# A change to a kernel

A Trainium2 kernel in raw Bass. Each change is traced through the code before it is run; then its result is given, and at the end why.

## The inputs

From the reference program:

~~~python
kernel_name = 'mk_vit_tower_postln_d1_tok_img768_r4_3446f7'
~~~

The reference program's inputs, by name, type and shape:

~~~text
x: float32 [64, 3, 128, 128]
L0_tok_patch_w: float32 [192, 3, 16, 16]
L0_tok_patch_b: float32 [192]
L0_tok_ln_g: float32 [192]
L0_tok_ln_b: float32 [192]
L0_tok_qkv_w: float32 [192, 576]
L0_tok_qkv_b: float32 [576]
L0_tok_proj_w: float32 [192, 192]
L0_tok_proj_b: float32 [192]
L0_tok_ff1_w: float32 [192, 768]
L0_tok_ff1_b: float32 [768]
L0_tok_ff2_w: float32 [768, 192]
L0_tok_ff2_b: float32 [192]
L0_attn_w_qkv: float32 [192, 576]
L0_attn_b_qkv: float32 [576]
L0_attn_w_proj: float32 [192, 192]
L0_attn_b_proj: float32 [192]
L0_ffn_Wg: float32 [3, 192]
L0_ffn_W1: float32 [3, 192, 768]
L0_ffn_b1: float32 [3, 768]
L0_ffn_W2: float32 [3, 768, 192]
L0_ffn_b2: float32 [3, 192]
~~~

## The kernel

This version passes the check below. Parts that the changes do not touch are left out, as marked.

~~~python
from contextlib import ExitStack
import numpy as np
import concourse.bass as bass
from concourse import mybir
F32 = mybir.dt.float32
F32R = mybir.dt.float32r
BF16 = mybir.dt.bfloat16
F16 = mybir.dt.float16
I32 = mybir.dt.int32
ACT = mybir.ActivationFunctionType
ALU = mybir.AluOpType
AX = mybir.AxisListType
P = 128
IMGS, TOK = 64, 64
D, FF, NH, DH = 192, 768, 12, 16
FA, FB = 128, 64
TILE = 512
NT = IMGS * TOK // TILE
BLK = TILE // P
# ... lines 20 to 22 left out
NE = 3
# ... lines 24 to 31 left out
HP = NH // 2
HA = FA // DH
HBN = NH - HA
VW = 2 * DH + 2
def need(eng, sem, value):
    if isinstance(value, int) and value <= 0:
        return
    eng.wait_ge(sem, value)
def tiles(eng, body, last, peeled=1):
# ... lines 41 to 43 left out
    with eng.Fori(0, pairs) as i:
# ... lines 45 to 64 left out
class Memory:
# ... lines 66 to 77 left out
    def sem(self, name):
        self.semaphores.append(self.nc.alloc_semaphore(f"{self.stage}_{name}"))
        return self.semaphores[-1]
    def sems(self, name, n):
        return [self.sem(f"{name}{i}") for i in range(n)]
def patch_stage(nc, stored, patches, w_patch, rows, ident_d, state_out):
    OWN = 4
    with ExitStack() as ctx:
# ... lines 86 to 107 left out
        s_w, s_const = m.sem("w_loaded"), m.sem("const_loaded")
        s_wh, s_wl, s_pos, s_half = m.sem("w_hi"), m.sem("w_lo"), m.sem("pos_ready"), m.sem("half_ready")
        s_ld = m.sems("patches_loaded", 2)
        s_lo_pool = m.sem("patch_lo_pool")
        s_hi, s_lo, s_emb, s_y = m.sem("patch_hi"), m.sem("patch_lo"), m.sem("embedded"), m.sem("emb_read")
        s_st, s_ag, s_ve, s_rs, s_z, s_x0, s_dup = (m.sem(n) for n in
            ("stats", "aggr", "var_eps", "rstd", "centered", "x0_ready", "x0_dup"))
        s_tr, s_oh, s_ol = m.sem("transposed"), m.sem("out_hi"), m.sem("out_lo")
        s_st_out = stored
        with nc.Block() as block:
            @block.sync
            def _(sp):
# ... lines 120 to 124 left out
                def load(t, u):
# ... lines 126 to 130 left out
                    src = patches[t] if isinstance(t, int) else patches[bass.ds(t, 1)].squeeze(0)
                    sp.dma_start(raw[:, u], src).then_inc(s_ld[u], 16)
# ... lines 133 to 137 left out
            def _(pool):
# ... lines 139 to 150 left out
                def store(t, u):
                    pool.wait_ge(s_oh, 2 * t + 2)
                    pool.wait_ge(s_ol, 2 * t + 2)
                    dst = state_out[:, :, bass.ds(t * TILE, TILE)]
                    pool.dma_start(dst, out[:, u].bitcast(F32)).then_inc(s_st_out[u], 16)
# ... lines 156 to 167 left out
            def _(act):
                def split(t, u):
                    need(act, s_ld[u], 16 * ((t - u) // 2 + 1) if isinstance(t, int) else (t - u) * 8 + 16)
                    need(act, s_emb, BLK * (t - 1))
                    for c in range(0, PC, 2):
                        nc.scalar.copy(xh[:, u, c:c + 2], raw[:, u, c:c + 2]).then_inc(s_hi, 1)
                def duplicate(t):
                    act.wait_ge(s_x0, BLK * t + BLK)
                    need(act, s_tr, 2 * t)
                    nc.scalar.copy(x0[:, :, P + FB:], x0[:, :, P:P + FB]).then_inc(s_dup, 1)
                def finish(t, u):
                    act.wait_ge(s_tr, 2 * t + 2)
                    need(act, s_st_out[u], 8 * (t - u))
                    nc.scalar.copy(out[:, u, 0], tr[:, 0]).then_inc(s_oh, 1)
                    nc.scalar.copy(out[:, u, 2], tr[:, 1]).then_inc(s_oh, 1)
# ... lines 183 to 191 left out
                nc.scalar.copy(wh[:], wraw[:]).then_inc(s_wh, 1)
# ... lines 193 to 278 left out
def ff_stage(nc, stored, name, state_in, state_out, w_ff, b_ff, ident_d, residual, operands=None, experts=None):
    LAG, HB = 3, 4
    RING = 6
    with ExitStack() as ctx:
# ... lines 283 to 291 left out
        gh = m.sb("gh", [P, RING, TILE], F32R)
# ... lines 293 to 297 left out
        s_wh, s_wl, s_idl, s_id, s_bias = (m.sem(n) for n in ("w_hi", "w_lo", "ident_loaded", "ident_ready", "bias_loaded"))
        s_ld = m.sems("x_loaded", 2)
        s_hid, s_g, s_gh, s_gl, s_ff2 = (m.sem(n) for n in ("hidden", "gelu", "gelu_hi", "gelu_lo", "second_used"))
        s_oh, s_ol = m.sem("out_hi"), m.sem("out_lo")
        s_st = stored
        if operands:
            q, kbA, kbB, vb = operands
            s_zero = m.sem("zeroed")
        if experts:
# ... lines 307 to 310 left out
            s_er, s_eh, s_el, s_es, s_eb = (m.sem(n) for n in
# ... lines 312 to 326 left out
        with nc.Block() as block:
            @block.sync
            def _(sp):
# ... lines 330 to 343 left out
                def load_piece(t, u):
                    n, at, to = piece(t, u)
                    sp.wait_ge(s_el, t)
                    sp.dma_start(eraw[:, 0:n], w_exp[:, bass.ds(at, n)]).then_inc(s_er, 16)
                def store_piece(t, u):
# ... lines 349 to 352 left out
                    sp.wait_ge(s_el, t + 1)
# ... lines 354 to 368 left out
            def _(pool):
                if operands:
# ... lines 371 to 373 left out
                    nc.gpsimd.memset(vb[:].rearrange("p a b c d e -> p (a b c d e)").bitcast(F32), 0.0).then_inc(s_zero, 1)
                    pool.wait_ge(s_zero, 1)
                    for par in range(2):
                        ones = vb[TOK * par:TOK * par + TOK].rearrange("p a i k h w -> p (a i) k h w")
                        nc.gpsimd.memset(ones[:, :, 0::3, :, 2 * DH + par:2 * DH + par + 1], 1.0).then_inc(s_zero, 1)
                if experts:
                    nc.gpsimd.memset(el[0:1, 0:1].bitcast(F32), 0.0).then_inc(s_el, 1)
                    pool.wait_ge(s_el, 1)
                def store(t, u):
                    if with_piece(t):
# ... lines 384 to 386 left out
                        nc.gpsimd.tensor_tensor(el[:, 0:n], eraw[:, 0:n], eh[:, 0:n].bitcast(F32), ALU.subtract).then_inc(s_el, 1)
# ... lines 388 to 394 left out
            def _(act):
                for f in range(NC):
                    act.wait_ge(s_w[f], 16)
                    nc.scalar.copy(chunk(wh, f), chunk(wraw, f)).then_inc(s_wh, 1)
# ... lines 399 to 404 left out
                def body(t, u):
                    if isinstance(t, int) and t == NT:
                        return finish(t - 1, 1 - u)
                    for f in range(NC):
# ... lines 409 to 411 left out
                        nc.scalar.activation(g[:, n % HB], hid[n % HB][:], ACT.Gelu_apprx_tanh,
                                             bias=bias[:, f:f + 1]).then_inc(s_g, 1)
                        if f == LAG + 1 and not (isinstance(t, int) and t == 0):
                            finish(t - 1, 1 - u)
                        if f == NC - 1 and with_piece(t):
# ... lines 417 to 419 left out
                            nc.scalar.copy(eh[:, 0:n], eraw[:, 0:n]).then_inc(s_eh, 1)
                tiles(act, body, NT)
            @block.vector
            def _(dve):
# ... lines 424 to 438 left out
                def body(t, u):
                    if isinstance(t, int) and t == NT:
                        return finish(t - 1, 1 - u)
                    for f in range(NC):
                        n = (NC * u + f)
                        dve.wait_ge(s_g, NC * t + f + 1)
                        need(dve, s_ff2, NC * t + f + 1 - RING)
                        nc.vector.tensor_copy(gh[:, n % RING], g[:, n % HB]).then_inc(s_gh, 1)
                        dve.wait_ge(s_gh, NC * t + f + 1)
                        nc.vector.tensor_tensor(gl[:, n % RING], g[:, n % HB], gh[:, n % RING].bitcast(F32),
# ... lines 449 to 453 left out
            def _(pe):
                def second(t, u, f):
# ... lines 456 to 460 left out
                    h, l = gh[:, n % RING], gl[:, n % RING]
# ... lines 462 to 474 left out
                def body(t, u):
# ... lines 476 to 480 left out
                    for f in range(NC):
                        n = NC * u + f
                        need(pe, s_g, NC * t + f + 1 - HB)
# ... lines 484 to 492 left out
def att_stage(nc, stored, s_kp, name, state_in, state_res, w_att, cols_d, ident_d, state_out=None, rows_d=None, sel_d=None,
# ... lines 494 to 498 left out
    with ExitStack() as ctx:
# ... lines 500 to 508 left out
        q, kbA, kbB, vb = operands
        ks = m.sb("ks", [P, 2, 2, 2, TILE], F32R)
        vt = m.sb("vt", [P, 2, 3, D], BF16)
# ... lines 512 to 527 left out
        s_wl, s_wh, s_c0, s_c, s_id = (m.sem(n) for n in ("w_lo", "w_hi", "biases_loaded", "consts_loaded", "ident"))
        s_w = m.sems("w_loaded", 4)
        s_x, s_res = m.sems("x_loaded", 2), m.sems("res_loaded", 2)
        s_kb, s_pre = m.sems("k_placed", 2), m.sem("preloaded")
        s_qk, s_qkh, s_qkl = m.sem("qk"), m.sem("qk_hi"), m.sem("qk_lo")
        s_v, s_va, s_vr, s_vb2, s_vr2, s_vc, s_vpd, s_vpa = (m.sem(n) for n in
            ("v", "v_first", "v_rest", "v_second", "v_rest2", "v_third", "v_placed_dve", "v_placed_act"))
        s_sc, s_mx, s_sub, s_ex, s_eh, s_el = (m.sem(n) for n in ("scores", "max", "sub", "exp", "e_hi", "e_lo"))
        s_t, s_th, s_tl, s_pv, s_rc, s_nm, s_dup = (m.sem(n) for n in
            ("e_transposed", "et_hi", "et_lo", "pv", "recip", "normed", "o_dup"))
        s_ot, s_oth, s_otl, s_pj = m.sem("o_transposed"), m.sem("ot_hi"), m.sem("ot_lo"), m.sem("projected")
        s_oh, s_ol = m.sem("out_hi"), m.sem("out_lo")
        s_st = stored
        if normed:
            rows = m.sb("rows", [P, D], F32)
            sel = m.sb("sel", [P, 2], F32)
            y = m.sb("y", [P, D], F32)
            st = m.sb("st", [P, 6], F32)
            mv = m.sb("mv", [P, 2], F32)
            ve = m.sb("ve", [P, 1], F32)
            mark = m.sb("mark", [P, 1], F32)
            half = m.sb("half", [P, 1], F32)
            rstd = m.sb("rstd", [P, 1], F32)
            out = m.sb("out", [P, 2, D], F32)
            s_y, s_bs, s_ag, s_ve, s_rt, s_mm, s_half = (m.sem(n) for n in
                ("y", "stats", "aggr", "var_eps", "rstd", "mean", "half"))
            s_me = m.sem("means_out")
        else:
            out = m.sb("out", [P, 1, 3, TILE], F32R)
        def weights(at):
            return wh[:, 0, at:], wl[:, 0, at:], wh[:, 1, at:], wl[:, 1, at:]
        WK, WV, WO = weights(0), weights(4 * P), weights(WQ)
        cuts = (0, 2 * P, 4 * P, WQ, WQ + WP)
        WCH = len(cuts) - 1
        def part(w, k):
            return w[:, :, cuts[k]:cuts[k + 1]]
        wraw = m.sb("wraw", [P, 2, WQ + WP], F32)
        idraw = m.sb("idraw", [P, 2 * (D if normed else P)], F32)[:]
        def at_start(t):
            return isinstance(t, int) and t == 0
# ... lines 568 to 574 stand in the diff
            if j == 2 and not (isinstance(t, int) and t >= NT - 1):
                return t + 1, 1 - u, 0
            return None
        def out_of(t, j):
            if normed or j not in (0, 3):
                return None
# ... lines 581 to 589 stand in the diff
        with nc.Block() as block:
            @block.sync
            def _(sp):
                w_d = w_att.rearrange("p (a b) -> p a b", a=2)
                sp.dma_start(part(wraw, 0), part(w_d, 0)).then_inc(s_w[0], 16)
                sp.dma_start(x[:, 0].bitcast(F32), state_in[:, :, 0:TILE]).then_inc(s_x[0], 16)
                sp.dma_start(cols[:], cols_d).then_inc(s_c0, 16)
                for k in range(1, WCH):
                    sp.dma_start(part(wraw, k), part(w_d, k)).then_inc(s_w[k], 16)
                sp.dma_start(idraw, ident_d[0]).then_inc(s_c, 16)
                sp.dma_start(idf[:], ident_d[1]).then_inc(s_c, 16)
                if normed:
                    sp.dma_start(rows[:], rows_d).then_inc(s_c, 16)
                    sp.dma_start(sel[:], sel_d).then_inc(s_c, 16)
                sp.dma_start(x[:, 1].bitcast(F32), state_in[:, :, TILE:2 * TILE]).then_inc(s_x[1], 16)
                for to, src in preload:
                    sp.dma_start(to[:], src).then_inc(s_pre, 16)
                sp.dma_start(res[:, 0].bitcast(F32), state_res[:, :, 0:TILE]).then_inc(s_res[0], 16)
                def place(t, u, unit):
                    read, made = BLK * (t - 1) + 2 * unit + 2, 4 * t + 2
                    first = isinstance(t, int) and t == 0
                    if not isinstance(t, int):
                        read, made = sp.snap(read), sp.snap(made)
                    need(sp, s_sc, read)
                    sp.wait_ge(s_qkl, 1 if first else made)
                    for hd in range(HA):
# ... lines 616 to 626 stand in the diff
                        place(t + 1, 1 - u, 0)
                        place(t + 1, 1 - u, 1)
                        need(sp, s_pj, t * (4 if normed else 2))
                        sp.dma_start(res[:, 1 - u].bitcast(F32),
                                     state_res[:, :, bass.ds((t + 1) * TILE, TILE)]).then_inc(s_res[1 - u], 16)
                def load_x(t, u):
                    sp.wait_ge(s_v, 2 * (t - 1))
                    sp.dma_start(x[:, u].bitcast(F32), state_in[:, :, bass.ds(t * TILE, TILE)]).then_inc(s_x[u], 16)
                place(0, 0, 0)
                place(0, 0, 1)
                load_x(2, 0)
                body(0, 0)
                with sp.Fori(0, 2) as i:
                    for d in (1, 2):
                        load_x(2 * i + d + 2, d % 2)
                        body(2 * i + d, d % 2)
                load_x(7, 1)
                body(5, 1)
                body(6, 0)
                if preload:
                    sp.wait_ge(s_pre, 16 * len(preload))
# ... lines 648 to 654 stand in the diff
                def slot(t, u, j):
                    n = BLK * t + j
                    with_norm = normed and not (isinstance(n, int) and not 4 <= n < LASTS + 4)
                    if with_norm:
                        pool.wait_ge(s_ve, n - 3)
                        nc.gpsimd.tensor_tensor(rstd[:], ve[:], half[:], ALU.pow).then_inc(s_rt, 1)
                    if not (isinstance(t, int) and t >= NT):
# ... lines 662 to 667 stand in the diff
                    if j == 0 and out_of(t, j) is not None:
                        pool.wait_ge(s_oh, 2 * (t - 1))
                        pool.wait_ge(s_ol, 2 * (t - 1))
                        pool.dma_start(state_out[:, :, bass.ds((t - 2) * TILE, TILE)], out[:, 0].bitcast(F32)).then_inc(s_st[0], 16)
                tiles(pool, lambda t, u: [slot(t, u, j) for j in range(BLK)], NT, 2)
                if not normed:
                    slot(NT + 1, (NT + 1) % 2, 0)
                if normed:
                    pool.wait_ge(s_st[0], 16 * LASTS // 2)
                    pool.wait_ge(s_st[1], 16 * LASTS // 2)
                else:
                    pool.wait_ge(s_st[0], 16 * NT)
            @block.scalar
            def _(act):
                for k in range(WCH):
                    act.wait_ge(s_w[k], 16)
                    nc.scalar.copy(part(wh, k), part(wraw, k)).then_inc(s_wh, 1)
                act.wait_ge(s_c0, 16)
                def project(t, u, j):
                    act.wait_ge(s_qk, 4 * t + j + 1)
                    b = cols[:, j:j + 1]
                    if j < 2:
                        for unit in range(2):
                            need(act, s_kb[unit], placed(unit, t - 1))
                        nc.scalar.activation(ks[:, u, j, 0], projected(t, j)[:], ACT.Identity, bias=b).then_inc(s_qkh, 1)
                    else:
                        need(act, s_sc, BLK * (t - 1))
                        dst = q[:, u, 2 * (j - 2)].rearrange("p (s n) -> p s n", n=P)[:, :, 0:TOK]
                        src = projected(t, j)[:].rearrange("p (s n) -> p s n", n=TOK)
                        nc.scalar.activation(dst, src, ACT.Identity, bias=b).then_inc(s_qkh, 1)
                def value_first(t, u, v):
                    k = 2 * t + v
                    src = pv[:, 0:2 * D].rearrange("p (b d) -> p b d", b=2)
                    act.wait_ge(s_v, k + 1)
                    need(act, s_vpd, 2 * k)
                    need(act, s_vpa, 2 * k)
                    nc.scalar.copy(vt[:, :, 0], src).then_inc(s_va, 1)
                def value_second(t, u, v):
# ... lines 706 to 722 stand in the diff
                    if made is not None:
                        act.wait_ge(s_pj, made + 1)
                        if j == 3:
                            need(act, s_st[0], 16 * (t - 1))
                        a = 0 if j == 3 else 1
                        nc.scalar.activation(out[:, 0, 2 * a], pp[:], ACT.Identity, bias=cols[:, 6 + a:7 + a]).then_inc(s_oh, 1)
                    if not (isinstance(n, int) and not 3 <= n < LASTS + 3):
                        act.wait_ge(s_ot, n - 2)
                        ou = u if j == 3 else 1 - u
                        at = slice(P * ((j + 1) % 4), P * ((j + 1) % 4) + P)
                        need(act, s_pj, (4 * (t - 1) if normed else 2 * (t - 1)) if not (isinstance(n, int) and n < 8) else 0)
                        nc.scalar.activation(ot[:, ou, 0, at], po[:, 0:P], ACT.Identity, bias=cols[:, 4:5]).then_inc(s_oth, 1)
                        nc.scalar.activation(ot[:, ou, 2, at], po[:, P:2 * P], ACT.Identity, bias=cols[:, 5:6]).then_inc(s_oth, 1)
                    if not (isinstance(t, int) and t >= NT - 1):
                        project(t + 1, 1 - u, j)
                    of = value_of(t, u, j)
                    if of:
                        value_second(*of)
                    if not (isinstance(t, int) and t >= NT):
                        act.wait_ge(s_sub, n + 1)
                        need(act, s_el, n - 1)
                        nc.scalar.activation(ee[:, j % 2], es[:], ACT.Exp, scale=DH ** -0.5).then_inc(s_ex, 1)
                        act.wait_ge(s_ex, n + 1)
                        need(act, s_t, n - 1)
                        nc.scalar.copy(eh[:, j % 2], ee[:, j % 2]).then_inc(s_eh, 1)
                    if not (isinstance(n, int) and not 1 <= n < LASTS + 1):
                        act.wait_ge(s_t, n)
                        need(act, s_pv, n - 2)
                        nc.scalar.copy(et[:, (j + 1) % 2, 1], pt[:, 1, 0:SC]).then_inc(s_tl, 1)
                    if not (isinstance(n, int) and not 2 <= n < LASTS + 2):
                        act.wait_ge(s_nm, 2 * (n - 1))
                        nc.scalar.copy(o[:, D:], o[:, FA:D]).then_inc(s_dup, 1)
                    if of:
                        value_third(*of)
                    if not (isinstance(t, int) and t >= NT - 1) and j % 2:
                        value_first(t + 1, 1 - u, j // 2)
                for j in range(BLK):
                    project(0, 0, j)
                act.wait_ge(s_c, 64 if normed else 32)
                nc.scalar.copy(idr[:].rearrange("p a b -> p (a b)"), idraw).then_inc(s_id, 1)
                nc.scalar.copy(idh[:], idf[:]).then_inc(s_id, 1)
                for v in range(2):
# ... lines 765 to 770 stand in the diff
            @block.vector
            def _(dve):
                for k in range(WCH):
                    dve.wait_ge(s_wh, k + 1)
                    nc.vector.tensor_tensor(part(wl, k), part(wraw, k), part(wh, k).bitcast(F32), ALU.subtract).then_inc(s_wl, 1)
                def project(t, u, j):
                    dve.wait_ge(s_qkh, 4 * t + j + 1)
                    b = cols[:, j:j + 1]
                    if j < 2:
                        if j == 0:
                            for unit in range(2):
                                need(dve, s_kb[unit], placed(unit, t - 1))
                        nc.vector.scalar_tensor_tensor(out=ks[:, u, j, 1], in0=projected(t, j)[:], scalar=b,
                                                       in1=ks[:, u, j, 0].bitcast(F32), op0=ALU.add,
                                                       op1=ALU.subtract).then_inc(s_qkl, 1)
                        return
                    r = slice(0, P) if j == 2 else slice(FB, P)
                    view = lambda k: q[r, u, k].rearrange("p (s n) -> p s n", n=P)[:, :, 0:TOK]
                    src = projected(t, j)[r].rearrange("p (s n) -> p s n", n=TOK)
                    hi, lo = (view(0), view(1)) if j == 2 else (view(2), view(2))
                    need(dve, s_sc, BLK * (t - 1))
                    nc.vector.scalar_tensor_tensor(out=lo, in0=src, scalar=cols[r, j:j + 1], in1=hi.bitcast(F32),
                                                   op0=ALU.add, op1=ALU.subtract).then_inc(s_qkl, 1)
                def rest(t, u, v):
                    k = 2 * t + v
                    src = pv[:, 0:2 * D].rearrange("p (b d) -> p b d", b=2)
                    dve.wait_ge(s_va, k + 1)
                    nc.vector.tensor_tensor(vr[:, 0], src, vt[:, :, 0], ALU.subtract).then_inc(s_vr, 1)
# ... lines 799 to 812 stand in the diff
                    c = n - 3
                    if with_norm:
                        need(dve, s_oh, c - 1)
                        dve.wait_ge(s_pj, c)
                        nc.vector.tensor_tensor(y[:], pp[:, 0:D], rows[:], ALU.add).then_inc(s_y, 1)
                        dve.wait_ge(s_y, c)
                        nc.vector.bn_stats(st[:], y[:]).then_inc(s_bs, 1)
                        dve.wait_ge(s_bs, c)
                        nc.vector.memset(mark[:], 0.0)
                        nc.vector.bn_aggr(mv[:], st[:]).then_inc(s_ag, 1)
                        dve.wait_ge(s_ag, c)
                        nc.vector.tensor_scalar(ve[:], mv[:, 1:2], EPS, None, ALU.add).then_inc(s_ve, 1)
                    made = out_of(t, j)
                    if made is not None:
                        a = 0 if j == 3 else 1
                        dve.wait_ge(s_oh, made + 1)
                        r, c = (slice(FB, P), 2) if a else (slice(0, P), 1)
                        nc.vector.scalar_tensor_tensor(out=out[r, 0, c], in0=pp[r], scalar=cols[r, 6 + a:7 + a],
                                                       in1=out[r, 0, 2 * a].bitcast(F32), op0=ALU.add,
                                                       op1=ALU.subtract).then_inc(s_ol, 1)
                    if not (isinstance(t, int) and t >= NT):
                        dve.wait_ge(s_sc, n + 1)
                        s3 = sc[:, 0:SC].rearrange("p (h k) -> p h k", h=NH)
                        need(dve, s_sub, n)
                        nc.vector.tensor_reduce(mx[:], s3, AX.X, ALU.max).then_inc(s_mx, 1)
# ... lines 838 to 848 left out
                    of = value_of(t, u, j)
                    if of:
                        rest(*of)
# ... lines 852 to 858 left out
                    if of:
                        second_rest(*of)
                    if with_norm:
                        dve.wait_ge(s_rt, c)
                        need(dve, s_mm, c - 1)
                        need(dve, s_st[j % 2], 8 * (n - 4 - j % 2))
                        nc.vector.tensor_scalar(out[:, j % 2], y[:], mv[:, 0:1], rstd[:], ALU.subtract,
                                                ALU.mult).then_inc(s_oh, 1)
                    if not (isinstance(n, int) and not 1 <= n < LASTS + 1):
                        dve.wait_ge(s_t, n)
                        need(dve, s_pv, n - 2)
                        nc.vector.tensor_copy(et[:, (j + 1) % 2, 0], pt[:, 0, 0:SC]).then_inc(s_th, 1)
                    if not (isinstance(n, int) and not 2 <= n < LASTS + 2):
                        dve.wait_ge(s_pv, n - 1)
                        need(dve, s_ot, n - 2)
                        for i in range(2):
                            r = slice(TOK * i, TOK * i + TOK)
                            pr = po[r, 0:HP * 2 * VW].rearrange("p (h i w) -> p h i w", h=HP, i=2)[:, :, i]
                            nc.vector.reciprocal(rs[r].rearrange("p (h c) -> p h c", c=2), pr[:, :, 2 * DH:]).then_inc(s_rc, 1)
                        for i in range(2):
                            r = slice(TOK * i, TOK * i + TOK)
                            pr = po[r, 0:HP * 2 * VW].rearrange("p (h i w) -> p h i w", h=HP, i=2)[:, :, i]
                            dve.wait_ge(s_rc, 2 * (n - 2) + i + 1)
                            nc.vector.tensor_tensor(o[r, 0:D].rearrange("p (h c d) -> p h c d", h=HP, c=2),
                                                    pr[:, :, 0:2 * DH].rearrange("p h (c d) -> p h c d", c=2),
# ... lines 884 to 897 stand in the diff
                    slot(NT + 1, (NT + 1) % 2, 0)
                if normed:
                    dve.wait_ge(s_mm, LASTS)
                    nc.vector.tensor_copy(means[:, 0:IMGS], sc[:, SC:SC + IMGS]).then_inc(s_me, 1)
                    nc.vector.tensor_copy(means[0:FB, IMGS:2 * IMGS], sc[0:FB, SC + IMGS:SC + 2 * IMGS]).then_inc(s_me, 1)
            @block.tensor
            def _(pe):
                def project(t, u, j):
                    xs = (x[:, u, 0], x[:, u, 1], x[:, u, 2])
                    if j == 0:
                        need(pe, s_x[u], 8 * (t - u) + 16)
                    first = isinstance(t, int) and t == 0
                    if first:
                        need(pe, s_qkl, j - 1)
                    else:
                        need(pe, s_qkl, 4 * t + j)
                    product_fm(nc, projected(t, j)[:], WK, slice(P * j, P * j + P), xs).then_inc(s_qk, 1)
                    if j % 2 and not first:
                        values(t, u, j // 2)
                def values(t, u, v):
                    xs = (x[:, u, 0], x[:, u, 1], x[:, u, 2])
                    need(pe, s_vr, 2 * t + v)
                    for b in range(2):
                        at = slice(P * (2 * v + b), P * (2 * v + b) + P)
                        last = product_tm(nc, pv[:, D * b:D * b + D], tuple(k[:, at] for k in xs), WV, slice(0, D))
                    last.then_inc(s_v, 1)
                def scores(t, u, j):
# ... lines 925 to 931 stand in the diff
                    for a in range(2):
                        kb = (kbA, kbB)[a]
                        o_ = sc[:, 0:HA * TOK] if a == 0 else sc[:, HA * TOK:SC]
                        for i in range(2):
                            at = slice(P * g + TOK * i, P * g + TOK * i + TOK)
                            kh, kl = kb[:, unit, 0, :, at], kb[:, unit, 1, :, at]
                            own = slice(P * (2 * j + i) - TOK * i, P * (2 * j + i) - TOK * i + P)
                            if a == 0:
                                qh, ql = q[:, u, 0, own], q[:, u, 1, own]
                                nc.tensor.matmul(o_, qh, kh, start=i == 0, stop=False)
                                nc.tensor.matmul(o_, qh, kl, start=False, stop=False)
                                last = nc.tensor.matmul(o_, ql, kh, start=False, stop=i == 1)
                            else:
                                qb = q[:, u, 2, own]
                                nc.tensor.matmul(o_, qb, kh, start=i == 0, stop=False)
                                last = nc.tensor.matmul(o_, qb, kl, start=False, stop=i == 1)
                    last.then_inc(s_sc, 1)
                def image_means(n, j):
                    need(pe, s_sub, n if not (isinstance(n, int) and n > LASTS) else LASTS)
                    pe.wait_ge(s_oh, n - 4)
                    src = out[:, (j - 1) % 2]
                    c = SC + 2 * (n - 5)
                    nc.tensor.matmul(sc[:, bass.ds(c, 2)], src[:, 0:P], sel[:], start=True, stop=True)
                    nc.tensor.matmul(sc[0:FB, bass.ds(c + IMGS, 2)], src[:, P:D], sel[:], start=True,
                                     stop=True).then_inc(s_mm, 1)
                def slot(t, u, j):
# ... lines 958 to 970 left out
                    if not (isinstance(n, int) and not 1 <= n < LASTS + 1):
                        pe.wait_ge(s_el, n)
                        need(pe, s_th, n - 1)
                        need(pe, s_tl, n - 1)
                        for e, src in ((0, eh), (1, el)):
                            for hp in range(HP):
                                last = nc.tensor.transpose(pt[:, e, P * hp:P * hp + P], src[:, (j + 1) % 2, P * hp:P * hp + P], idh[:])
                        last.then_inc(s_t, 1)
                    if not (isinstance(n, int) and not 2 <= n < LASTS + 2):
# ... lines 980 to 983 left out
                        if jj == 0 or jj == 2:
                            tt = (t if j >= 2 else t - 1)
                            pe.wait_ge(s_vpa, 4 * tt + 2 * (jj // 2) + 2)
                            pe.wait_ge(s_vpd, 4 * tt + 2 * (jj // 2) + 2)
                        for hp in range(HP):
                            o_ = po[:, 2 * VW * hp:2 * VW * hp + 2 * VW].rearrange("p (i w) -> p i w", i=2)
                            terms = [(0, 0), (0, 1), (0, 2), (1, 0), (1, 1)]
                            for k, (e, v) in enumerate(terms):
                                last = nc.tensor.matmul(o_, et[:, j % 2, e, P * hp:P * hp + P], vb[:, uu, :, 3 * jj + v, hp],
                                                        start=k == 0, stop=k == len(terms) - 1)
                        last.then_inc(s_pv, 1)
# ... lines 995 to 1027 left out
def route_stage(nc, means, wg, C, hidden, lists, weights):
    with ExitStack() as ctx:
# ... lines 1030 to 1040 left out
        s_d, s_p, s_e, s_z = m.sem("dve_step"), m.sem("product"), m.sem("exp"), m.sem("zeros_stored")
        before, image = C[0:IMGS, 0:IMGS], C[0:IMGS, IMGS:IMGS + 1]
# ... lines 1043 to 1118 left out
def moe_stage(nc, stored, hidden, lists, weights, first, second, ident_d, out_d):
    UN = 4
    HB, AB, RING = 3, 3, 2 * NC
    with ExitStack() as ctx:
# ... lines 1123 to 1129 left out
        gh = m.sb("gh", [P, RING, TILE], F32R)
# ... lines 1131 to 1144 left out
        s_id, s_half, s_end = m.sem("ident"), m.sem("half"), m.sem("last_rows_stored")
        s_x = m.sems("x_loaded", UN)
        s_w1, s_w2 = m.sems("w1_loaded", 2), m.sems("w2_loaded", 2)
        s_dup, s_tr, s_xh, s_xl = m.sem("x_dup"), m.sem("transposed"), m.sem("x_hi"), m.sem("x_lo")
        s_hid, s_g, s_gh, s_gl, s_acc = (m.sem(n) for n in ("hidden", "gelu", "gelu_hi", "gelu_lo", "summed"))
        s_wc, s_ya, s_yb, s_bs, s_ag, s_ve, s_rt, s_o = (m.sem(n) for n in
            ("weight", "biased", "added", "stats", "aggr", "var_eps", "rstd", "out_ready"))
        s_st = stored
        def blocks(eng, body):
            body(0, 0)
            with eng.Fori(0, (NB - 2) // UN) as i:
# ... lines 1156 to 1165 left out
        def entry(eng, at, most):
            return eng.value_load(lists[0:1, bass.ds(at, 1)], min_val=0, max_val=most)
        def load_image(eng, b, r, s):
            rows = entry(eng, GRP * b + s, IMGS * TOK)
            if s == 0:
                need(eng, s_o, BLK * (b - 2) if not isinstance(b, int) or b > 3 else 0)
            eng.dma_start(xt[TOK * (s % 2):TOK * (s % 2) + TOK, r, s // 2, 0:D],
                          hidden[bass.ds(rows, TOK), :]).then_inc(s_x[r], 16)
        def store_image(eng, p, u, j, i, sem):
            rows = entry(eng, SLOTS + GRP * p + 2 * j + i, (IMGS + SLOTS - 1) * TOK)
            eng.wait_ge(s_o, BLK * p + j + 1 + BLK)
            eng.dma_start(out_d[bass.ds(rows, TOK), :], out[TOK * i:TOK * i + TOK, u, j]).then_inc(sem, 16)
        W1 = lambda u: (w1[:, u, 0:FF], w1[:, u, 2 * FF:3 * FF], w1[:, u, FF:2 * FF], w1[:, u, 3 * FF:4 * FF])
        with nc.Block() as block:
            @block.sync
            def _(sp):
# ... lines 1182 to 1186 left out
                def load1(b, r):
                    u = r % 2
                    e = entry(sp, 2 * SLOTS + b, NE - 1)
                    need(sp, s_g, NC * (b - 1))
                    sp.dma_start(w1[:, u].bitcast(F32), first[:, bass.ds(e * W1C, W1C)]).then_inc(s_w1[u], 16)
# ... lines 1192 to 1220 left out
                            store_image(pool, p, u, j, i, s_st[u])
                blocks(pool, body)
                for u in range(2):
                    pool.wait_ge(s_st[u], 16 * (GRP * NB // 2 - (BLK if u == (NB - 1) % 2 else 0)))
            @block.scalar
            def _(act):
                def duplicate(b, r):
                    need(act, s_x[r], 16 * GRP // UN * (b - r) + 16 * GRP)
                    need(act, s_tr, 2 * (b - 2))
                    nc.scalar.copy(xt[:, r, :, D:], xt[:, r, :, FA:D]).then_inc(s_dup, 1)
                def ready(b, r):
                    u = r % 2
                    act.wait_ge(s_tr, 2 * b + 2)
                    need(act, s_hid, NC * (b - 1))
                    nc.scalar.copy(xs[:, u, 0], tr[:, 0]).then_inc(s_xh, 1)
                    nc.scalar.copy(xs[:, u, 2], tr[:, 1]).then_inc(s_xh, 1)
                def body(b, r):
                    u = r % 2
                    if ended(b):
                        return
                    need(act, s_w1[u], 8 * (b - u) + 16)
                    for f in range(NC):
                        n = NC * u + f
                        k = NC * b + f
                        act.wait_ge(s_hid, k + 1)
# ... lines 1246 to 1251 stand in the diff
                        ready(b + 1, (r + 1) % UN)
                for s in range(GRP // 2, GRP):
                    load_image(act, 0, 0, s)
                duplicate(0, 0)
                ready(0, 0)
                blocks(act, body)
            @block.vector
            def _(dve):
                def ready(b, r):
                    u = r % 2
                    dve.wait_ge(s_xh, 2 * b + 1)
                    nc.vector.tensor_tensor(xs[:, u, 1], tr[:, 0], xs[:, u, 0].bitcast(F32), ALU.subtract).then_inc(s_xl, 1)
                    dve.wait_ge(s_xh, 2 * b + 2)
                    low = xs[FB:P, u, 2]
                    nc.vector.tensor_tensor(low, tr[FB:P, 1], low.bitcast(F32), ALU.subtract).then_inc(s_xl, 1)
                def finish(b, r):
                    u = r % 2
                    nc.vector.tensor_copy(wc[:], weights[:, bass.ds(BLK * b, BLK)]).then_inc(s_wc, 1)
                    dve.wait_ge(s_wc, b + 1)
                    for j in range(BLK):
                        k = BLK * b + j
                        c = k + 1
                        dve.wait_ge(s_acc, c)
                        nc.vector.tensor_tensor(ya[:], acc[j % 2][:, 0:D], w2[:, u, 2 * NC * D:].bitcast(F32), ALU.add).then_inc(s_ya, 1)
                        dve.wait_ge(s_ya, c)
                        nc.vector.scalar_tensor_tensor(out=yb[:, j], in0=ya[:], scalar=wc[:, j:j + 1], in1=xt[:, r, j, 0:D],
                                                       op0=ALU.mult, op1=ALU.add).then_inc(s_yb, 1)
                        dve.wait_ge(s_yb, c)
                        nc.vector.bn_stats(st[:], yb[:, j]).then_inc(s_bs, 1)
                        dve.wait_ge(s_bs, c)
                        nc.vector.memset(mark[:], 0.0)
                        nc.vector.bn_aggr(mv[:, j], st[:]).then_inc(s_ag, 1)
                    dve.wait_ge(s_ag, BLK * b + BLK)
                    nc.vector.tensor_scalar(ve[:], mv[:, :, 1], EPS, None, ALU.add).then_inc(s_ve, 1)
                    dve.wait_ge(s_rt, b + 1)
                    need(dve, s_st[u], 8 * GRP * (b - u))
                    for j in range(BLK):
                        nc.vector.tensor_scalar(out[:, u, j], yb[:, j], mv[:, j, 0:1], rstd[:, j:j + 1], ALU.subtract,
                                                ALU.mult).then_inc(s_o, 1)
                def body(b, r):
                    u = r % 2
                    if not ended(b):
# ... lines 1294 to 1303 stand in the diff
                        ready(b + 1, (r + 1) % UN)
                    if started(b):
                        finish(b - 1, (r - 1) % UN)
                nc.vector.memset(mark[:], 0.0).then_inc(s_o, BLK)
                ready(0, 0)
                blocks(dve, body)
            @block.tensor
            def _(pe):
                pe.wait_ge(s_id, 16)
                def transpose(b, r):
                    pe.wait_ge(s_dup, b + 1)
                    need(pe, s_xl, 2 * b)
                    for k in range(2):
                        for j in range(BLK):
                            last = nc.tensor.transpose(tr[:, k, P * j:P * j + P], xt[:, r, j, P * k:P * k + P], idf[:])
                        last.then_inc(s_tr, 1)
                def second_product(b, r):
                    u = r % 2
                    need(pe, s_w2[u], 8 * (b - u) + 16)
                    pe.wait_ge(s_gl, NC * b + NC)
                    for j in range(BLK):
                        need(pe, s_ya, BLK * b + max(j - 1, 0))
                        o = acc[j % 2][:, 0:D]
                        at = slice(P * j, P * j + P)
                        for f in range(NC):
                            n = NC * u + f
                            h, l = gh[:, n, at], gl[:, n, at]
# ... lines 1331 to 1334 left out
                        last.then_inc(s_acc, 1)
                def body(b, r):
                    u = r % 2
                    if not ended(b):
                        need(pe, s_w1[u], 8 * (b - u) + 16)
                        pe.wait_ge(s_xl, 2 * b + 2)
                        for f in range(NC):
                            n = NC * u + f
                            need(pe, s_g, NC * b + f + 1 - HB)
# ... lines 1344 to 1407 left out
def build(nc, arrays, debug=False, upto=9):
# ... lines 1409 to 1414 left out
    first = nc.dram_tensor("expert_first", (P, NE * W1C), F32, kind="Internal").ap()
# ... lines 1416 to 1419 left out
    with (
        nc.sbuf_tensor("means", [P, 2 * IMGS], F32) as means,
        nc.sbuf_tensor("lists", [1, 2 * SLOTS + NB], I32) as lists,
        nc.sbuf_tensor("weights", [P, SLOTS // 2], F32) as weights,
        nc.sbuf_tensor("gate", [P, 2, NE], F32) as wg,
        nc.sbuf_tensor("routing", [P, 3 * P + SLOTS], F32) as consts,
    ):
        patch_stage(nc, stored[0], ins["patches"], ins["w_patch"], ins["rows"], idf, x0)
        with (
            nc.sbuf_tensor("q", [P, 2, 3, GRP * P], F32R) as q,
            nc.sbuf_tensor("kbA", [P, 2, 2, HA, 2 * P], F32R) as kbA,
            nc.sbuf_tensor("kbB", [P, 2, 2, HBN, 2 * P], F32R) as kbB,
            nc.sbuf_tensor("vb", [P, 2, 2, BLK * 3, HP, VW], BF16) as vb,
        ):
            operands = (q, kbA, kbB, vb)
# ... lines 1435 to 1437 left out
            ff_stage(nc, stored[3], "ff2", x2, x3, ins["w_ff"], ins["b_ff"], ins["ident"], True,
                     experts=(ins["w_exp"], ins["b1_exp"], ins["b2_exp"], first, second))
# ... lines 1440 to 1443 left out
        moe_stage(nc, stored[5], h, lists, weights, first, second, idf, out)
# ... lines 1445 to 1453 left out
~~~

## The check

Each version is built for the chip and then run in the instruction-level simulator with its race detector on. The run must end, and the outputs must be finite and agree with the reference within bounds. A version can fail by a data race, a semaphore race, a deadlock, NaN or inf, wrong values, a read of memory that it has not written, or a refusal by the build. The simulator fills memory that was never written with NaN and refuses most reads of bytes that still belong to an earlier tile.

## Change 1, to the kernel above

~~~diff
--- before.py
+++ after.py
@@ -568,7 +568,7 @@
         def projected(t, j):
             return po if isinstance(t, int) and t == 0 and j % 2 else pq
         def placed(unit, count):
-            return 16 * 16 * count - (16 * 2 * HBN if unit == 0 else 0)
+            return 16 * 16 * count - (16 * HBN if unit == 0 else 0)
         def value_of(t, u, j):
             if j == 0 and not (isinstance(t, int) and not 1 <= t < NT):
                 return t, u, 1
@@ -581,9 +581,18 @@
             if isinstance(t, int) and not (1 <= t <= NT if j == 3 else 2 <= t <= NT + 1):
                 return None
             return 2 * (t - 1) if j == 3 else 2 * (t - 2) + 1
-        def place_b(eng, u, unit, sem):
+        def place_values(eng, copy, t, u, v, par, sem, after=False):
+            eng.wait_ge(s_vc, 2 * t + v + 1)
+            need(eng, s_pv, BLK * (t - 1))
+            for i in range(2):
+                src = vt[TOK * i:TOK * i + TOK].rearrange("p b t (h c d) -> p (b t) h c d", c=2, d=DH)[:, :, :, par]
+                dst = vb[TOK * par:TOK * par + TOK, u, i, 6 * v:6 * v + 6, :, DH * par:DH * par + DH]
+                copy(dst, src).then_inc(sem, 1)
+                if after:
+                    eng.wait_ge(sem, 4 * t + 2 * v + i + 1)
+        def place_b(eng, u, unit, sem, halves=(0, 1)):
             for hd in range(HBN):
-                for k in range(2):
+                for k in halves:
                     r = slice(FB * k + DH * hd, FB * k + DH * hd + DH)
                     eng.dma_start(kbB[r, unit, :, hd, :].bitcast(F32),
                                   ks[r, u, 1, :, 2 * P * unit:2 * P * unit + 2 * P].bitcast(F32)).then_inc(sem, 16)
@@ -616,11 +625,9 @@
                         r = slice(DH * hd, DH * hd + DH)
                         sp.dma_start(kbA[r, unit, :, hd, :].bitcast(F32),
                                      ks[r, u, 0, :, 2 * P * unit:2 * P * unit + 2 * P].bitcast(F32)).then_inc(s_kb[unit], 16)
-                    if first and unit == 0:
-                        return
                     if first:
                         sp.wait_ge(s_qkl, made)
-                    place_b(sp, u, unit, s_kb[unit])
+                    place_b(sp, u, unit, s_kb[unit], (0,) if first and unit == 0 else (0, 1))
                 def body(t, u):
                     last = isinstance(t, int) and t >= NT - 1
                     if not last:
@@ -648,7 +655,7 @@
             @block.gpsimd
             def _(pool):
                 pool.wait_ge(s_qkl, 2)
-                place_b(pool, 0, 0, s_kp)
+                place_b(pool, 0, 0, s_kp, (1,))
                 if normed:
                     nc.gpsimd.memset(half[:], -0.5).then_inc(s_half, 1)
                     pool.wait_ge(s_half, 1)
@@ -662,6 +669,10 @@
                         pool.wait_ge(s_eh, n + 1)
                         need(pool, s_t, n - 1)
                         nc.gpsimd.tensor_tensor(el[:, j % 2], ee[:, j % 2], eh[:, j % 2], ALU.subtract).then_inc(s_el, 1)
+                    of = value_of(t, u, j)
+                    if of:
+                        pool.wait_ge(s_el, n + 1)
+                        place_values(pool, nc.gpsimd.tensor_copy, *of, 1, s_vpa, True)
                     if with_norm:
                         pool.wait_ge(s_oh, n - 3)
                         pool.dma_start(hidden[bass.ds((n - 4) * P, P), :], out[:, j % 2]).then_inc(s_st[j % 2], 16)
@@ -706,17 +717,8 @@
                     act.wait_ge(s_vr, 2 * t + v + 1)
                     nc.scalar.copy(vt[:, :, 1], vr[:, 0]).then_inc(s_vb2, 1)
                 def value_third(t, u, v):
-                    k = 2 * t + v
-                    act.wait_ge(s_vr2, k + 1)
+                    act.wait_ge(s_vr2, 2 * t + v + 1)
                     nc.scalar.copy(vt[:, :, 2], vr[:, 1]).then_inc(s_vc, 1)
-                    act.wait_ge(s_vc, k + 1)
-                    need(act, s_pv, BLK * (t - 1))
-                    for i in range(2):
-                        place_v(nc.scalar.copy, u, v, 1, i).then_inc(s_vpa, 1)
-                def place_v(copy, u, v, par, i):
-                    src = vt[TOK * i:TOK * i + TOK].rearrange("p b t (h c d) -> p (b t) h c d", c=2, d=DH)[:, :, :, par]
-                    dst = vb[TOK * par:TOK * par + TOK, u, i, 6 * v:6 * v + 6, :, DH * par:DH * par + DH]
-                    return copy(dst, src)
                 def slot(t, u, j):
                     n = BLK * t + j
                     made = out_of(t, j)
@@ -765,6 +767,7 @@
                     value_first(0, 0, v)
                     value_second(0, 0, v)
                     value_third(0, 0, v)
+                    place_values(act, nc.scalar.copy, 0, 0, v, 1, s_vpa)
                 tiles(act, lambda t, u: [slot(t, u, j) for j in range(BLK)], NT, 2)
                 if not normed:
                     slot(NT + 1, (NT + 1) % 2, 0)
@@ -799,14 +802,6 @@
                 def second_rest(t, u, v):
                     dve.wait_ge(s_vb2, 2 * t + v + 1)
                     nc.vector.tensor_tensor(vr[:, 1], vr[:, 0], vt[:, :, 1], ALU.subtract).then_inc(s_vr2, 1)
-                def place_values(t, u, v):
-                    k = 2 * t + v
-                    dve.wait_ge(s_vc, k + 1)
-                    need(dve, s_pv, BLK * (t - 1))
-                    for i in range(2):
-                        src = vt[TOK * i:TOK * i + TOK].rearrange("p b t (h c d) -> p (b t) h c d", c=2, d=DH)[:, :, :, 0]
-                        dst = vb[0:TOK, u, i, 6 * v:6 * v + 6, :, 0:DH]
-                        nc.vector.tensor_copy(dst, src).then_inc(s_vpd, 1)
                 def slot(t, u, j):
                     n = BLK * t + j
                     with_norm = normed and not (isinstance(n, int) and not 4 <= n < LASTS + 4)
@@ -884,14 +879,14 @@
                                                     rs[r].rearrange("p (h c) -> p h c", c=2).unsqueeze(3).broadcast_to([TOK, HP, 2, DH]),
                                                     ALU.mult).then_inc(s_nm, 1)
                     if of:
-                        place_values(*of)
+                        place_values(dve, nc.vector.tensor_copy, *of, 0, s_vpd)
                 dve.wait_ge(s_c0, 16)
                 for j in range(BLK):
                     project(0, 0, j)
                 for v in range(2):
                     rest(0, 0, v)
                     second_rest(0, 0, v)
-                    place_values(0, 0, v)
+                    place_values(dve, nc.vector.tensor_copy, 0, 0, v, 0, s_vpd)
                 dve.wait_ge(s_c, 64 if normed else 32)
                 tiles(dve, lambda t, u: [slot(t, u, j) for j in range(BLK)], NT, 2)
                 if not normed:
@@ -925,7 +920,7 @@
                     n = BLK * t + j
                     unit, g = j // 2, j % 2
                     if isinstance(t, int) and t == 0 and j == 0:
-                        pe.wait_ge(s_kp, 16 * 2 * HBN)
+                        pe.wait_ge(s_kp, 16 * HBN)
                     pe.wait_ge(s_kb[unit], placed(unit, t + 1))
                     pe.wait_ge(s_qkl, 4 * t + 4)
                     need(pe, s_sub, n)
@@ -1246,6 +1241,10 @@
                         need(act, s_gl, k - 3)
                         nc.scalar.activation(g[:, n % 4], hid[n % HB][:], ACT.Gelu,
                                              bias=w1[:, u, 4 * FF + f:4 * FF + f + 1].bitcast(F32)).then_inc(s_g, 1)
+                        act.wait_ge(s_g, k + 1)
+                        if f == 0:
+                            need(act, s_acc, BLK * (b - 1))
+                        nc.scalar.copy(gh[:, n], g[:, n % 4]).then_inc(s_gh, 1)
                         if f == NC // 2 and not final(b):
                             duplicate(b + 1, (r + 1) % UN)
                     if not final(b):
@@ -1294,10 +1293,8 @@
                         for f in range(NC):
                             n = NC * u + f
                             k = NC * b + f
-                            dve.wait_ge(s_g, k + 1)
                             if f == 0:
                                 need(dve, s_acc, BLK * (b - 1))
-                            nc.vector.tensor_copy(gh[:, n], g[:, n % 4]).then_inc(s_gh, 1)
                             dve.wait_ge(s_gh, k + 1)
                             nc.vector.tensor_tensor(gl[:, n], g[:, n % 4], gh[:, n].bitcast(F32), ALU.subtract).then_inc(s_gl, 1)
                     if not final(b):
~~~

### Trace

1. Hunks in order.
- `placed`: the unit 0 offset goes from `16 * 2 * HBN` to `16 * HBN`.
- New `place_values(eng, copy, ...)` reads `vt`, writes `vb`, waits on `s_vc` and `s_pv`, and raises `sem`. `place_b` gains `halves`.
- SP `place`: the early return for tile 0, unit 0 goes, and SP places half 0 of `kbB`.
- Pool start: half 1 only, on `s_kp`.
- Pool slot: waits on `s_el`, then places parity 1 on `s_vpa`.
- ACT: `value_third` loses its `s_vc` and `s_pv` waits and placement. The prologue places (0,0,v).
- DVE: uses the shared `place_values` on `s_vpd`.
- PE: waits `s_kp >= 16 * HBN`.
- `moe_stage`: ACT copies `gh` with waits on `s_g` and `s_acc`. DVE loses the `s_g` wait and that copy.

2. K placement counts. FA=128 and DH=16 give HA=8 and HBN=4. A full unit is 8+8=16 DMAs, 256. Tile 0 unit 0 on SP is 8+4=12 DMAs, 192. `placed(0,1)` = 256-64 = 192. The pool issues 4 DMAs, 64, and PE waits for 64. Rows for half 0 are 0..63 and for half 1 are 64..127, so every row is placed once. Counts agree.

3. Does SP read `ks[..,1,..]` too early? `made` is 4*0+2 = 2, and with `first` SP waits `s_qkl >= 2` before `place_b`. DVE's second increment follows its wait `s_qkh >= 2`, so both hi and lo parts exist. The pool waits for the same value. DVE needs no `s_kb` placement from SP for tile 0. Closed.

4. Could another DMA meet the 192 early? Place(1,·,0) needs `s_sc >= 2`, and PE issued those scores after `s_kb[0] >= 192`. For the later overwrite of `ks` slot 0 (tile 2, made in tile 1's slots), the pool's DMA reads are ordered by PE's `s_kp` wait, then `s_sc`, then DVE `s_sub`, which ACT waits for in slot 0. Closed.

5. Counts of `s_vpa`. The ACT prologue raises it by 2 for v=0 and by 2 for v=1, to 4. The first pool placement is slot t=0, j=2, `value_of` = (1,1,0): its waits after each copy are 4+0+0+1=5 and 6. Slot (1,0) gives (1,1,1): 7 and 8. A middle one, (4,0,0), ends at 18. The last, (7,1,1), ends at 32. PE asks 4*tt+2 or 4*tt+4, matching.

6. Two engines now raise `s_vpa`. Can a pool increment stand in for an ACT one? The pool's first placement waits `s_vc >= 3`. The third `s_vc` comes from `value_third(1,1,0)`, issued after `value_first` with k=2 waited `s_vpa >= 4` on ACT. All four ACT increments thus precede the pool's first. PE's waits of 2 and 4 can be met only by ACT, and later values only by the serial pool. No semaphore race.

7. `vt` reuse. The pool reads all three terms of `vt` for k. ACT's next `value_first(k+1)` needs `s_vpa >= 2(k+1)` and `s_vpd` likewise, and the second and third terms follow on ACT. For k=2t+2 (slot (t,1)) the bound 4t+4 is reached by the pool in slot (t,0), and for t=0 by the ACT prologue. For k=2t+3 (slot (t,3)) the bound 4t+6 is reached in slot (t,2). Dropping the `s_vc` wait from ACT leaves the readers covered, since both placers wait `s_vc >= 2*t+v+1`.

8. `vb` reuse. The placer waits `s_pv >= 4(t-1)`, which covers every PV product of tile t-2, the last user of half u. For t=2 that is 4: slots 0 to 3. Pool and DVE write partitions 64..127 and 0..63. PE reads after both counts. Closed.

9. Does losing ACT's `s_pv` wait expose another ACT write? `et` still waits `s_pv` at n-2. The `o` duplicate waits `s_nm`, behind DVE's `s_ot` wait. `ot` waits on `s_pj`. Nothing printed leaned on the removed one.

10. Does the pool block in a cycle? In slot n it waits for ACT's `value_third` of slot n. That needs `s_vr2` from DVE slot n and `s_nm >= 2(n-1)`, hence PE's PV in slot n. That PV asks for values placed in an earlier slot or, at j=2, for (t,0), placed in slot (t-1,2). PE transposes need `s_el >= n`, from pool slot n-1. DVE's `s_rt` wait in slot n is met by the pow at the head of pool slot n. The hidden store after the placement is first needed two slots later. No cycle. The wait `s_el >= n+1` follows this slot's own subtraction, since `of` implies t < NT.

11. Is the pool copy legal? Operands are SBUF bf16 with three free dims of 6, 6 and 16. For i=0 the source starts at partition 0 and the destination at 64. The Trainium skill says each core serves its 16 partitions for ordinary work, and states no rule on differing start partitions of input and output. This stays a small risk. The skill also warns that consecutive pool instructions do not order the cores. Here the waits after each copy, and on `s_el` before them, cover that.

12. `moe_stage` data. NC=6, ring 12. At k, ACT's gelu writes `g[n % 4]` after `s_gl >= k-3`. The `s_g >= k+1` wait then orders its read by the copy. `gh[n]` last held k-12: PE's reads are covered by `s_acc >= 4(b-1)`, DVE's by the `s_gl` wait. DVE reads `g` after `s_gh >= k+1`, behind ACT's own `s_g` wait, so the dropped wait is implied. PE's second product waits `s_gl`, behind `gh`. `s_gh` has one incrementer, and the F32R copy on ACT resembles that of `wh`.

13. Can ACT's `s_acc` wait at f=0 block? For b=2 it needs 4: the second product of block 0. PE's body for block 2 can need gelu counts beyond f=0, so the product of block b-2 must be issued before that. The PE lines placing `second_product` are left out. DVE's `finish(b - 1)` in body b indicates a lag of one block, putting block b-2's product in PE body b-1. Its needs there (among them `s_ya` of `finish(b-2)`, run in DVE body b-1, and `s_gl` of earlier blocks) do not touch ACT body b. No cycle in the printed lines.

14. Weighing. No certain fault is found. The riskiest new access is the pool's read of `vt` and write of `vb[64:128]`: the read is closed by `eng.wait_ge(s_vc, 2 * t + v + 1)` with `value_first`'s `need(act, s_vpa, 2 * k)`, the write against PE's earlier reads by `need(eng, s_pv, BLK * (t - 1))`. Residual doubts are the pool's partition shift and the unseen PE order. The forecast is a pass.

Verdict before the run: it passes the check (chance of passing: 84 in 100).

### Result

The version passed the check.

## Why change 1 passed

A near version failed with a data race:

~~~text
RaceCondition: Serialization hazard (Pool instruction with Q7 core 4 writing SBUF partitions 64-79 then Pool instruction with Q7 core 0 writing SBUF partitions 64-79): the earlier instruction is Pool instruction #51 and engine Pool is only synchronized with Pool instructions through #50 when the current instruction issues; two Q7 cores both reading, or both writing, the same 16 SBUF partitions at the same time can corrupt data and hang the Pool engine (seen on trn2 hardware). Make the Pool engine wait for the earlier instruction's completion before it issues the current one.
Earlier instruction:
[cut]
~~~

From that version to this one:

~~~diff
--- before.py
+++ after.py
@@ -672,4 +672,5 @@
                     of = value_of(t, u, j)
                     if of:
+                        pool.wait_ge(s_el, n + 1)
                         place_values(pool, nc.gpsimd.tensor_copy, *of, 1, s_vpa, True)
                     if with_norm:
~~~

It could most easily have broken in the pool slot, where the `vb` copies now follow the subtraction `nc.gpsimd.tensor_tensor(el[:, j % 2], ...)`. That subtraction starts at partition 0, so Q7 core 4 writes partitions 64-79. The first copy, with `par` 1, writes `vb[TOK * par:...]` from partition 64. By the settled rule that cores count from the operand's start, core 0 writes 64-79 there.

The near version lacked `pool.wait_ge(s_el, n + 1)`. Its message names this pattern: core 4 writing 64-79, then core 0 writing 64-79, with Pool synchronized only through #50. Instruction #51 is likely the subtraction, since the only differing line waits for its increment. `s_vc` comes from ACT and says nothing about the subtraction's completion.

In this version the subtraction's own `.then_inc(s_el, 1)` brings the semaphore to n+1, so all cores have finished it.

Inside `place_values`, `eng.wait_ge(sem, 4 * t + 2 * v + i + 1)` completes the i=0 copy before the i=1 copy, whose `vt` source starts at 64 instead of 0. It also completes the i=1 copy before the next partition-0 subtraction.

The overlap rule comes from the message. The skill page on GPSIMD supports the need for a completion wait, because consecutive Pool instructions are not a barrier between cores.

The trace in hindsight. The forecast was right. Step 11 decided the pool risk: it cited the missing barrier between cores and said "the waits after each copy, and on `s_el` before them, cover that". It did not work out the overlap of core 4 and core 0 on 64-79, and step 14 named the `vt` and `vb` reuse as riskiest instead.

The recounts agree: 12 DMAs give 192, the pool's 4 give 64, and `s_vpa` runs 4, 6, 8, 18, 32.

Step 13 rested on left-out PE lines and inferred the place of `second_product`. The pass settles its cycle doubt for the simulator. It also shows that the build and simulator accept the pool's partition shift doubted in step 11; behaviour on a chip is not run.

To carry over. When Pool compute instructions with different start partitions follow one another, count the Q7 cores from each operand's start and look for a completion wait wherever two cores meet on the same 16 partitions, before the new copies and after each one.
